# Two-layer attention model with Sinkhorn mixing, gating and low-rank feed-forward

A Trainium2 kernel in Tile, and a series of changes to it. Each change is traced through the code, then its result is given.

The kernel runs two batches of 1024 rows through a first attention layer with Sinkhorn-mixed residuals, then a causal second layer of eight head groups per batch with a gated low-rank feed-forward. Nearly every fp32 matmul operand is split into an fp16 high and low part, and `mm3` sums three passes in PSUM; ScalarE, VectorE and GpSimd do normalisation, softmax and the splits, and DMA transposes build `xT` and `PT`. Working tiles come from tagged slots, and PSUM is divided into three `pp`, four `s` and one `av` tile of 512 fp32 each, which are the eight 2 KiB banks that the Trainium skill's page "PSUM — Partial Sum Buffer" gives. `layer1_attn` walks 16 groups of 32 row steps, and after each `row_step` runs the functions that `fill` lists for that step, those from `extra` first. The framework derives all semaphores from the tile accesses, so slot counts and code order decide what can proceed.

## The inputs

The reference program's inputs, by name, type and shape:

~~~text
L0_attn_x: float32 [2, 1024, 512]
L0_attn_Wqkv: float32 [512, 384]
L0_attn_bqkv: float32 [384]
L0_attn_Wo: float32 [128, 512]
L0_attn_bo: float32 [512]
L0_ffn_W_res: float32 [16, 512]
L0_ffn_W_pre: float32 [4, 512]
L0_ffn_W_post: float32 [4, 512]
L0_ffn_H_res_base: float32 [4, 4]
L0_ffn_H_pre_base: float32 [4]
L0_ffn_H_post_base: float32 [4]
L0_ffn_gate: float32 [1]
L0_ffn_W_branch: float32 [128, 128]
L1_attn_Wq: float32 [4096, 512]
L1_attn_Wk_down: float32 [256, 512]
L1_attn_Wv_down: float32 [256, 512]
L1_attn_Wk_up: float32 [1024, 256]
L1_attn_Wv_up: float32 [1024, 256]
L1_attn_Wo: float32 [512, 4096]
L1_ffn_weight: float32 [512, 512]
L1_ffn_lora_A: float32 [8, 512, 16]
L1_ffn_lora_B: float32 [8, 16, 512]
L1_ffn_gw1: float32 [32, 512]
L1_ffn_gb1: float32 [32]
L1_ffn_ln_gamma: float32 [32]
L1_ffn_ln_beta: float32 [32]
L1_ffn_gw2: float32 [8, 32]
L1_ffn_gb2: float32 [8]
~~~

## The kernel

This version passes the check below.

~~~python
import itertools
import math
from contextlib import ExitStack
import concourse.bass as bass
import concourse.tile as tile
from concourse import mybir
from concourse._compat import with_exitstack
F16 = mybir.dt.float16
F32 = mybir.dt.float32
AF = mybir.ActivationFunctionType
ALU = mybir.AluOpType
AX = mybir.AxisListType
PSUM = bass.MemoryType.PSUM
P = 128
S = 1024
NB = 2
NT = S // P
H = 512
NC = H // P
NH = 32
NG = 8
NEG = -1e+30
CAPACITY = 768.0
LN_EPS = 1e-5
RMS_EPS = 1.1920929e-07
FB, HB, PB, LB, XB, WB = 4, 3, 3, 3, 4, 5
QR = 32
NR = P // QR
LG = ((0, 1, 2, 3), (4, 5, 6, 7))
MP = (1, 3, 6, 7)
NP = (1, 3, 5, 7)
LP = ((0, 1, 2, 4, 5, 6, 7), (0,))
F0 = (((0, 1, 2, 3), (4, 5, 6, 7)), (range(0, 8),))
FP = ((0, 2, 0, 2, 0, 2, 0, 2), (1, 1, 1, 1, 1, 1, 1, 1))
X1 = 4
SH = 4
SK0, SKN, MX0 = 1, 120, 18
AVD, WOD = 5, 9
KVN, QN, QNN, QH = 16, 18, 24, 1
BS, BP, BV = 4, 3, 1
CQ, CV = (0, 1), (1, 0)
PSCALE = 16384.0
@with_exitstack
def tile_model(ctx: ExitStack, tc: tile.TileContext, out: bass.AP, a: dict):
    nc = tc.nc
    V, A, G = nc.vector, nc.scalar, nc.gpsimd
    const = ctx.enter_context(tc.tile_pool(name="const", bufs=1))
    sb = ctx.enter_context(tc.tile_pool(name="sb", bufs=2))
    ps = ctx.enter_context(tc.tile_pool(name="ps", bufs=2, space=PSUM))
    count = [0]
    def T(tag, shape, dt=F32, bufs=None):
        count[0] += 1
        kw = {} if bufs is None else {"bufs": bufs}
        return sb.tile(shape, dt, tag=tag, name=f"{tag}_{count[0]}", **kw)
    def C(name, shape, dt=F32):
        return const.tile(shape, dt, tag=name, name=name)
    def PP(shape=(P, 512)):
        count[0] += 1
        return ps.tile(list(shape), F32, tag="pp", name=f"pp_{count[0]}", bufs=BP)
    def bc(ap, axis, n):
        return ap.unsqueeze(axis).to_broadcast(
            [*ap.shape[:axis], n, *ap.shape[axis:]])
    PASSES = ((0, 0), (0, 1), (1, 0))
    def mm3(dst, pairs):
        n = len(pairs)
        for i, (lhs, rhs) in enumerate(pairs):
            for j, (l, r) in enumerate(PASSES):
                nc.tensor.matmul(dst, lhs(l), rhs(r),
                                 start=(i == 0 and j == 0),
                                 stop=(i == n - 1 and j == 2))
    def split_pool(stage, hl_hi, hl_lo, scale):
        G.tensor_scalar(stage, stage, scale, 1.0, ALU.mult, ALU.mult)
        G.tensor_scalar(hl_hi, stage, 1.0, 1.0, ALU.mult, ALU.mult)
        G.tensor_tensor(hl_lo, stage, hl_hi, ALU.subtract)
    def split_dve(src, hl_hi, hl_lo, scale):
        V.tensor_scalar(hl_hi, src, scale, None, ALU.mult)
        V.scalar_tensor_tensor(hl_lo, src, scale, hl_hi, ALU.mult, ALU.subtract)
    def evac(src, hl_hi, hl_lo, scale):
        A.activation(hl_hi, src, AF.Copy, scale=scale)
        return V.scalar_tensor_tensor(hl_lo, src, scale, hl_hi, ALU.mult, ALU.subtract)
    A.preload_act_table_set("natural_log_exp_and_others")
    mask = C("mask", [P, 512], mybir.dt.bfloat16)
    G.memset(mask, 0.0)
    G.affine_select(mask[:, 512 - QR:512], mask[:, 512 - QR:512], [[-4, QR]],
                    ALU.is_ge, NEG, base=0, channel_multiplier=1)
    ones = C("ones", [P, P], F16)
    G.memset(ones, 1.0)
    pm = C("pm", [P, 8])
    for e in range(8):
        G.memset(pm[:, e:e + 1], 8.0 - e)
    acc = {}
    def load_x(b):
        for t in range(NT):
            acc[b, t] = C(f"acc{b}_{t}", [P, H])
            nc.sync.dma_start(acc[b, t], a["x"][(b * NT + t) * P:(b * NT + t + 1) * P, :])
    load_x(0)
    w0 = T("cmp", [P, NC * 2 * S], F16, bufs=1)
    cut = [0]
    def part0(*shape):
        n = math.prod(shape)
        v = w0[:, cut[0]:cut[0] + n]
        cut[0] += n
        return v
    wqk0 = part0(NC, 2, 256).rearrange("p (c l n) -> p c l n", c=NC, l=2)
    wv0 = part0(NC, 2, 152).rearrange("p (c l n) -> p c l n", c=NC, l=2)
    wb0 = part0(2, P).rearrange("p (l n) -> p l n", l=2)
    wo0 = T("wo", [P, 2, H], F16, bufs=WB)
    st_v = T("P", [P, NC, 152], bufs=PB)
    nc.sync.dma_start(st_v.rearrange("p c n -> p (c n)"), a["Wvr"])
    consts = C("consts", [P, 385])
    nc.sync.dma_start(consts, a["consts"].partition_broadcast(P))
    base24, gate, gb1 = consts[:, 0:24], consts[:, 24:25], consts[:, 25:57]
    gam, bet, gb2 = consts[:, 57:89], consts[:, 89:121], consts[:, 121:129]
    gw2 = consts[:, 129:385]
    st_qk = T("P", [P, NC, 256], bufs=PB)
    nc.sync.dma_start(st_qk.rearrange("p c n -> p (c n)"), a["Wqk"])
    bqkv = C("bqkv", [P, 3])
    nc.sync.dma_start(bqkv, a["bqkv"])
    st_o = T("P", [P, 5 * P], bufs=PB)
    nc.sync.dma_start(st_o, a["Wbo"])
    bo_st = T("Q", [1, H], bufs=2)
    nc.sync.dma_start(bo_st, a["bo"].unsqueeze(0))
    bo = T("wo", [1, 2, H], F16, bufs=WB)
    row = C("row", [1, P], F16)
    G.memset(row, 32.0)
    gs = C("gs", [P, 2])
    def split_w0a():
        evac(st_v[:, :, 128:152], wv0[:, :, 0, 128:152], wv0[:, :, 1, 128:152], 256.0)
        evac(st_v[:, :, 0:128], wv0[:, :, 0, 0:128], wv0[:, :, 1, 0:128], 8.0)
    def split_w0b():
        evac(st_qk, wqk0[:, :, 0, :], wqk0[:, :, 1, :], 8.0)
        A.activation(bqkv, bqkv, AF.Copy, scale=32.0)
        split_pool(st_o[:, 0:P], wb0[:, 0], wb0[:, 1], 32.0)
        split_pool(st_o[:, P:], wo0[:, 0], wo0[:, 1], 32.0)
        split_pool(bo_st, bo[:, 0], bo[:, 1], 32.0)
        A.activation(gs[:, 1:2], gate, AF.Exp, scale=-1.0)
        V.tensor_scalar(gs[:, 0:1], gs[:, 1:2], 1.0, 4.0, ALU.add, ALU.mult)
        V.reciprocal(gs[:, 0:1], gs[:, 0:1])
        V.tensor_tensor(gs[:, 1:2], gs[:, 1:2], gs[:, 0:1], ALU.mult)
    last_pool, last_row, last_T = [None], [None], [None]
    last_hi, last_lo, last_hm = [None], [None], [None]
    def after(*insts):
        st = ExitStack()
        for i in insts:
            st.enter_context(tc.issue_after(i.ins))
        return st
    def rsqrt(y, ve, tag):
        t = T(tag, list(ve.shape), bufs=2)
        A.activation(t, ve, AF.Ln)
        A.activation(y, t, AF.Exp, scale=-0.5)
        V.tensor_tensor(t, y, y, ALU.mult)
        V.tensor_tensor(t, t, ve, ALU.mult)
        V.tensor_scalar(t, t, -0.5, 1.5, ALU.mult, ALU.add)
        V.tensor_tensor(y, y, t, ALU.mult)
    def layernorm(b, tag):
        mv = C(f"mv{tag}{b}", [P, NT, 2])
        rs = C(f"rs{tag}{b}", [P, 3, NT])
        return mv, rs
    def layernorm_tiles(b, mv, rs, ts):
        ve = T("ve", [P, NT], bufs=2)
        sl = slice(ts[0], ts[-1] + 1)
        for t in ts:
            st = T("bnst", [P, 6], bufs=2)
            V.bn_stats(st, acc[b, t])
            V.bn_aggr(mv[:, t, :], st)
        V.tensor_scalar(ve[:, sl], mv[:, sl, 1], LN_EPS, None, ALU.add)
        rsqrt(rs[:, 0, sl], ve[:, sl], "rs")
        V.tensor_scalar(rs[:, 2, sl], rs[:, 0, sl], 4.0, None, ALU.mult)
        V.scalar_tensor_tensor(rs[:, 1, sl], mv[:, sl, 0], -1.0, rs[:, 2, sl],
                               ALU.mult, ALU.mult)
    def normed_T(b, mv, rs, t, dst, pool, tags=(("f2k", FB), ("h2k", HB))):
        xn = T(tags[0][0], [P, NC, P], bufs=tags[0][1])
        xf = xn.rearrange("p c d -> p (c d)")
        hl = T(tags[1][0], [P, NC, 2, P], F16, bufs=tags[1][1])
        if pool == 2:
            A.activation(xf, acc[b, t], AF.Identity, scale=rs[:, 2, t:t + 1], bias=rs[:, 1, t:t + 1])
        elif pool:
            G.tensor_scalar(xf, acc[b, t], rs[:, 2, t:t + 1], rs[:, 1, t:t + 1], ALU.mult, ALU.add)
        else:
            V.tensor_scalar(xf, acc[b, t], rs[:, 2, t:t + 1], rs[:, 1, t:t + 1], ALU.mult, ALU.add)
        last_hi[0] = A.activation(hl[:, :, 0, :], xn, AF.Copy)
        eng = G if pool else V
        lo = eng.tensor_tensor(hl[:, :, 1, :], xn, hl[:, :, 0, :], ALU.subtract)
        (last_pool if pool else last_lo)[0] = lo
        last_T[0] = nc.sync.dma_start_transpose(dst, hl.rearrange("p c l d -> p (c l d)"))
    def proj_T(w, xT, half):
        p = PP()
        sl = slice(4 * half, 4 * half + 4)
        mm3(p, [(lambda l, c=c: w(c, l), lambda r, c=c: xT[:, sl, 2 * c + r, :])
                for c in range(NC)])
        return p
    def rows_scores(q, K, W):
        pieces = [(0, W)] if W <= 512 else [(0, W // 2), (W // 2, W // 2)]
        got = []
        for o, w in pieces:
            count[0] += 1
            pt = ps.tile([P, 512], F32, tag="s", name=f"s_{count[0]}", bufs=BS)
            mm3(pt[:, :w], [(q, lambda r: K[:, r, o:o + w])])
            got.append((o, w, pt))
        return got
    def rows_exp(pieces, causal, scale):
        W = pieces[-1][0] + pieces[-1][1]
        Pm = T("P", [P, S], bufs=PB)
        nm = T("nm", [P, 2], bufs=4)
        last = None
        for k, (o, w, pt) in enumerate(pieces):
            first = 1.0e30 if last is None else last
            if causal and o + w == W:
                last_row[0] = V.tensor_tensor_reduce(Pm[:, o:o + w], pt[:, :w], mask[:, 512 - w:],
                                       -scale, first, ALU.add, ALU.min,
                                       nm[:, k:k + 1])
            else:
                last_row[0] = V.tensor_scalar(Pm[:, o:o + w], pt[:, :w], -scale, first,
                                ALU.mult, ALU.min, accum_out=nm[:, k:k + 1])
            last = nm[:, k:k + 1]
        r = T("r", [P, 2], bufs=4)
        A.activation(Pm[:, :W], Pm[:, :W], AF.Exp, bias=last, scale=-1.0,
                     accum_out=r[:, 0:1])
        return Pm, r, W
    def rows_pad(W):
        n = -(-W // P)
        hl = T("Phl", [P, 2 * S], F16, bufs=LB)[:, :2 * n * P].rearrange("p (l k) -> p l k", l=2)
        if W < n * P:
            G.memset(hl[:, :, W:], 0.0)
        return hl
    def rows_hi(Pm, r, W, pool, hl):
        V.reciprocal(r[:, 1:2], r[:, 0:1])
        A.activation(r[:, 1:2], r[:, 1:2], AF.Copy, scale=PSCALE)
        if pool:
            A.activation(Pm[:, :W], Pm[:, :W], AF.Copy, scale=r[:, 1:2])
            A.activation(hl[:, 0, :W], Pm[:, :W], AF.Copy)
        else:
            A.activation(hl[:, 0, :W], Pm[:, :W], AF.Copy, scale=r[:, 1:2])
    def rows_lo(Pm, r, W, pool, hl, dst):
        if pool:
            G.tensor_tensor(hl[:, 1, :W], Pm[:, :W], hl[:, 0, :W], ALU.subtract)
        else:
            V.scalar_tensor_tensor(hl[:, 1, :W], Pm[:, :W], r[:, 1:2], hl[:, 0, :W],
                                   ALU.mult, ALU.subtract)
        nc.sync.dma_start_transpose(dst, hl.rearrange("p l k -> p (l k)"))
    pending = []
    def row_step(q=None, K=None, W=None, causal=None, scale=None, dst=None, pool=None):
        if q is not None:
            pieces = rows_scores(q, K, W)
        old = None
        if pending:
            old = pending.pop()
            rows_hi(*old[:5])
        if q is not None:
            pending.append((*rows_exp(pieces, causal, scale), pool, rows_pad(W), dst))
        if old:
            rows_lo(*old)
    def out_tile():
        count[0] += 1
        return ps.tile([P, 512], F32, tag="av", name=f"av_{count[0]}", bufs=BV)
    def attn_out(p, Vh, PT, nj):
        for j in range(nj):
            for k, (l, r) in enumerate(PASSES):
                nc.tensor.matmul(p, Vh(j, l), PT[:, r * nj + j].rearrange("p a b -> p (a b)"),
                                 start=(j == 0 and k == 0),
                                 stop=(j == nj - 1 and k == 2))
    SC0 = 1.0 / (math.sqrt(128.0) * 1024.0)
    logit, Hm, sk = {}, {}, {}
    def front0(b):
        mv, rs = layernorm(b, "a")
        xT = T("xT", [P, NT, 2 * NC, P], F16, bufs=1)
        for ts in F0[b]:
            layernorm_tiles(b, mv, rs, ts)
            for t in ts:
                if b == 0:
                    tags = ("wq", 4), (("h2k", HB), ("wo", WB))[t % 2]
                    normed_T(b, mv, rs, t, xT[:, t], FP[b][t], tags)
                    if t == X1:
                        with tc.issue_after(last_T[0].ins):
                            load_x(1)
                else:
                    normed_T(b, mv, rs, t, xT[:, t], FP[b][t])
            if b == 0 and ts[0] == 0:
                split_w0a()
        lead = [x[0] for x in (last_pool, last_hi, last_lo)]
        ms = T("rms", [P, NT], bufs=2)
        V.tensor_tensor(ms, rs[:, 0], rs[:, 0], ALU.mult)
        V.tensor_tensor(ms, ms, mv[:, :, 1], ALU.mult)
        V.tensor_scalar(ms, ms, RMS_EPS, None, ALU.add)
        rf = T("rf", [P, NT], bufs=2)
        rsqrt(rf, ms, "rs")
        V.tensor_scalar(rf, rf, 1.0 / 1024.0, None, ALU.mult)
        lg = C(f"lg{b}", [P, NT, 24])
        Vh = T("V", [P, NT, 2, P], F16, bufs=2)
        for t in range(NT):
            p = PP()
            mm3(p[:, :152], [(lambda l, c=c: xT[:, t, 2 * c + l, :],
                              lambda r, c=c: wv0[:, c, r, :]) for c in range(NC)])
            V.scalar_tensor_tensor(lg[:, t, :], p[:, 128:152], rf[:, t:t + 1], base24,
                                   ALU.mult, ALU.add)
            if CV[b]:
                vf = T("y", [P, P], bufs=1)
                A.activation(vf, p[:, 0:128], AF.Copy)
                A.activation(Vh[:, t, 0, :], vf, AF.Copy)
                G.tensor_tensor(Vh[:, t, 1, :], vf, Vh[:, t, 0, :], ALU.subtract)
            else:
                evac(p[:, 0:128], Vh[:, t, 0, :], Vh[:, t, 1, :], 1.0)
        logit[b] = lg
        hh = C(f"hh{b}", [P, NT, 2, 4])
        l4 = lg[:, :, 16:24].rearrange("p t (k n) -> p t k n", k=2)
        mx = T("hmx", [P, NT, 2], bufs=1)
        V.tensor_reduce(mx, l4, AX.X, ALU.max)
        V.tensor_tensor(hh, l4, bc(mx, 3, 4), ALU.subtract)
        A.activation(hh, hh, AF.Exp)
        V.tensor_reduce(mx, hh, AX.X, ALU.add)
        V.reciprocal(mx, mx)
        V.tensor_tensor(hh, hh, bc(mx, 3, 4), ALU.mult)
        V.tensor_scalar(hh[:, :, 1, :], hh[:, :, 1, :], 1.0 / 128.0, None, ALU.mult)
        if b == 0:
            with after(*lead):
                split_w0b()
        Q = T("Q", [P, 2, S], F16, bufs=2)
        K = T("K", [P, 2, S], F16, bufs=2)
        for half in range(2):
            sl = slice(512 * half, 512 * half + 512)
            for k, dst in ((0, Q), (1, K)):
                p = proj_T(lambda c, l: wqk0[:, c, l, k * P:(k + 1) * P], xT, half)
                if CQ[b]:
                    qf = T("f2k", [P, 512], bufs=FB)
                    A.activation(qf, p, AF.Identity, bias=bqkv[:, k:k + 1])
                    A.activation(dst[:, 0, sl], qf, AF.Copy)
                    G.tensor_tensor(dst[:, 1, sl], qf, dst[:, 0, sl], ALU.subtract)
                    continue
                A.activation(dst[:, 0, sl], p, AF.Identity, bias=bqkv[:, k:k + 1])
                V.scalar_tensor_tensor(dst[:, 1, sl], p, bqkv[:, k:k + 1],
                                       dst[:, 0, sl], ALU.add, ALU.subtract)
        return Q, K, Vh, xT, hh, rs
    def branch0(b, xT, hh):
        y4s = []
        for t in range(NT):
            p = PP((P, 4, P))
            for n in range(4):
                mm3(p[:, n], [(lambda l: xT[:, t, 2 * n + l, :], lambda r: wb0[:, r, :])])
            y4 = T("wq", [P, 4, P], bufs=4)
            for n in range(4):
                A.activation(y4[:, n], p[:, n], AF.Copy, scale=hh[:, t, 0, n:n + 1])
            G.tensor_tensor(y4[:, 0:2], y4[:, 0:2], y4[:, 2:4], ALU.add)
            y = T("ysum", [P, P], bufs=8)
            G.tensor_tensor(y, y4[:, 0], y4[:, 1], ALU.add)
            y4s.append(y)
        return y4s
    def branch0_add(b, t, y4, hh):
        y = y4
        y4 = T("f2k", [P, 4, P], bufs=FB)
        G.tensor_tensor(y4, bc(y, 1, 4), bc(hh[:, t, 1, :], 2, P), ALU.mult)
        af = acc[b, t]
        G.tensor_tensor(af, af, y4.rearrange("p i c -> p (i c)"), ALU.add)
    def attn0_rows(b, half, Q, K):
        PTs = []
        for i in range(4 * half, 4 * half + 4):
            if i % 2 == 0:
                PTs.append(T("PT", [P, 2 * NT, 2, P], F16, bufs=3))
            row_step(lambda l: Q[:, l, i * P:(i + 1) * P], K, S, False, SC0, PTs[-1][:, :, i % 2],
                     i in LP[b])
        row_step()
        return PTs
    def attn0_out(b, half, Vh, PTs):
        p = out_tile()
        for k in range(2):
            attn_out(p[:, 256 * k:256 * k + 256], lambda j, l: Vh[:, j, l, :], PTs[k], NT)
        ao = T("f2k", [P, 512], bufs=FB)
        bv = bqkv[:, 2:3]
        A.activation(ao, p, AF.Identity, bias=bv, scale=1.0 / PSCALE)
        hl = T("wo", [P, 2, 512], F16, bufs=WB)
        A.activation(hl[:, 0], ao, AF.Copy)
        G.tensor_tensor(hl[:, 1], ao, hl[:, 0], ALU.subtract)
        for q in range(4):
            t = 4 * half + q
            p = PP()
            for r in range(2):
                nc.tensor.matmul(p, row, bo[:, r], start=(r == 0), stop=False)
            for k, (l, r) in enumerate(PASSES):
                nc.tensor.matmul(p, hl[:, l, q * P:(q + 1) * P], wo0[:, r, :],
                                 start=False, stop=(k == 2))
            V.scalar_tensor_tensor(acc[b, t], p, 1.0 / 1024.0, acc[b, t], ALU.mult, ALU.add)
    def sinkhorn(b, lg, lo=0, hi=NT):
        ts = slice(lo, hi)
        if (b, 0) not in sk:
            for k, n in enumerate((16, 16, 16, 4, 4, 8)):
                sk[b, k] = T(f"sk{k}", [P, NT, n], bufs=1)
            Hm[b] = C(f"Hm{b}", [P, NT, 4, 4])
        Z, Kt, M = [sk[b, k][:, ts].rearrange("p t (i j) -> p t i j", j=4) for k in range(3)]
        aa, bb = sk[b, 3][:, ts], sk[b, 4][:, ts]
        h2 = sk[b, 5][:, ts].rearrange("p t (i j) -> p t i j", j=2)
        Hb = Hm[b][:, ts]
        f2 = lambda x: x.rearrange("p t i j -> p (t i) j")
        f1 = lambda x: x.rearrange("p t i -> p (t i)")
        cols = lambda x: x.rearrange("p t i j -> p t j i")
        def over_i(x):
            return bc(x, 2, 4)
        def over_j(x):
            return bc(f1(x), 2, 4)
        V.tensor_scalar(Z.rearrange("p t i j -> p t (i j)"), lg[:, ts, 0:16], 10.0, None, ALU.mult)
        yield
        V.tensor_reduce(aa, Z, AX.X, ALU.max)
        V.tensor_tensor(f2(Z), f2(Z), over_j(aa), ALU.subtract)
        A.activation(M, Z, AF.Exp)
        V.tensor_reduce(aa, M, AX.X, ALU.add)
        A.activation(aa, aa, AF.Ln)
        V.tensor_tensor(f2(Z), f2(Z), over_j(aa), ALU.subtract)
        V.tensor_reduce(bb, cols(Z), AX.X, ALU.max)
        V.tensor_tensor(Z, Z, over_i(bb), ALU.subtract)
        A.activation(M, Z, AF.Exp)
        V.tensor_reduce(bb, cols(M), AX.X, ALU.add)
        A.activation(bb, bb, AF.Ln)
        V.tensor_tensor(Z, Z, over_i(bb), ALU.subtract)
        A.activation(Kt, Z, AF.Exp)
        yield
        def sums(d, x, rows):
            if b == 0:
                V.tensor_reduce(d, x if rows else cols(x), AX.X, ALU.add)
            elif rows:
                G.tensor_tensor(h2, x[:, :, :, 0:2], x[:, :, :, 2:4], ALU.add)
                G.tensor_tensor(d, h2[:, :, :, 0], h2[:, :, :, 1], ALU.add)
            else:
                h3 = h2.rearrange("p t i j -> p t (i j)").rearrange("p t (k j) -> p t k j", k=2)
                G.tensor_tensor(h3, x[:, :, 0:2, :], x[:, :, 2:4, :], ALU.add)
                G.tensor_tensor(d, h3[:, :, 0, :], h3[:, :, 1, :], ALU.add)
            V.reciprocal(d, d)
        E = V if b == 0 else G
        x = Kt
        for it in range(1, 50):
            if x is not Kt:
                E.tensor_tensor(M, Kt, over_i(bb), ALU.mult)
            sums(aa, x, True)
            x = M
            if b == 0:
                yield
            E.tensor_tensor(f2(M), f2(Kt), over_j(aa), ALU.mult)
            sums(bb, M, False)
            if it == 25:
                A.activation(aa, aa, AF.Ln)
                A.activation(bb, bb, AF.Ln)
                V.tensor_tensor(f2(Z), f2(Z), over_j(aa), ALU.add)
                V.tensor_tensor(Z, Z, over_i(bb), ALU.add)
                A.activation(Kt, Z, AF.Exp)
                x = Kt
            yield
        V.tensor_tensor(M, M, over_i(bb), ALU.mult)
        V.tensor_scalar(Hb, M, gs[:, 0:1], None, ALU.mult)
        for n in range(4):
            last_hm[0] = V.tensor_scalar(Hb[:, :, n, n], Hb[:, :, n, n], gs[:, 1:2], None, ALU.add)
    def mix0(b, t, rs, pool):
        xr = T("xr", [P, H], bufs=XB)
        with after(t0):
            nc.sync.dma_start(xr, a["x"][(b * NT + t) * P:(b * NT + t + 1) * P, :])
        with tc.issue_after(p0.ins):
            G.tensor_scalar(xr, xr, rs[:, 2, t:t + 1], rs[:, 1, t:t + 1], ALU.mult, ALU.add)
        for j in range(NC):
            xj = xr[:, j * P:(j + 1) * P]
            if pool:
                m = T("f2k", [P, H], bufs=FB)
                for i in range(NC):
                    A.activation(m[:, i * P:(i + 1) * P], xj, AF.Copy, scale=Hm[b][:, t, i, j:j + 1])
                G.tensor_tensor(acc[b, t], acc[b, t], m, ALU.add)
                continue
            for i in range(NC):
                d = acc[b, t][:, i * P:(i + 1) * P]
                V.scalar_tensor_tensor(d, xj, Hm[b][:, t, i, j:j + 1], d, ALU.mult, ALU.add)
    SC1 = 1.0 / (math.sqrt(128.0) * 128.0)
    xT1, cmp, last_lat = {}, {}, [None]
    def lat_weights():
        wl = T("PT", [P, 4, 2, NC, P], F16, bufs=3)
        for mc in range(4):
            st = T("f2k", [P, NC, P], bufs=FB)
            nc.gpsimd.dma_start(st, a["Wlat"][mc])
            split_pool(st, wl[:, mc, 0], wl[:, mc, 1], 32.0)
        return wl
    def lat_block(b, wl, th):
        return proj_T(lambda c, l: wl[:, l, c, :], xT1[b], th)
    def lat_evac(b, mc, th, p):
        cm = cmp[b]
        for hh in range(2):
            h = 2 * mc + hh
            for par in range(2):
                src = p[hh * 64:hh * 64 + 64, :].rearrange("p (m a e) -> p e a m", a=4, e=2)[:, par]
                dst = cm[par * 64:par * 64 + 64, :, :, h * P + 64 * th:h * P + 64 * th + 64]
                last_lat[0] = evac(src, dst[:, :, 0, :], dst[:, :, 1, :], 0.125)
    def latents(b, wl=None):
        cmp[b] = T("cmp", [P, NC, 2, S], F16, bufs=1)
        if wl is not None:
            for th in range(2):
                for mc in range(4):
                    lat_evac(b, mc, th, lat_block(b, wl[:, mc], th))
            return
        for mc in range(4):
            st = T("f2k", [P, NC, P], bufs=FB)
            nc.gpsimd.dma_start(st, a["Wlat"][mc])
            w1 = T("wq", [P, 2, NC, P], F16, bufs=4)
            split_pool(st, w1[:, 0], w1[:, 1], 32.0)
            for th in range(2):
                lat_evac(b, mc, th, lat_block(b, w1, th))
    def load_w(tag, src, scale, bufs):
        st = T("f2k", [P, 512], bufs=FB)
        nc.gpsimd.dma_start(st, src)
        hl = T(tag, [P, 2, 512], F16, bufs=bufs)
        split_pool(st, hl[:, 0], hl[:, 1], scale)
        return hl
    def kv(b, g):
        got = {}
        def load():
            w = load_w(*(("wo",) if g + b == 0 else ("h2k",)), a["Wup"][g], 32.0, HB if g + b else WB)
            got["w"] = w.rearrange("p l (s c d) -> p l s c d", s=2, c=2)
            got["K"] = T("K", [P, 2, S], F16, bufs=2)
            got["V"] = T("V", [P, 2, NT, P], F16, bufs=2)
        def keys(half):
            w, K, cm = got["w"], got["K"], cmp[b]
            sl = slice(512 * half, 512 * half + 512)
            p = PP()
            mm3(p, [(lambda l, c=c: w[:, l, 0, c, :],
                     lambda r, c=c: cm[:, c, r, sl]) for c in range(2)])
            evac(p, K[:, 0, sl], K[:, 1, sl], 1.0 / 64.0)
        def values(half):
            w, Vh, cm = got["w"], got["V"], cmp[b]
            p = PP((P, 4, P))
            for q in range(4):
                t = 4 * half + q
                mm3(p[:, q], [(lambda l, c=c: cm[:, 2 + c, l, t * P:(t + 1) * P],
                               lambda r, c=c: w[:, r, 1, c, :]) for c in range(2)])
            sl = slice(4 * half, 4 * half + 4)
            evac(p, Vh[:, 0, sl], Vh[:, 1, sl], 1.0 / 64.0)
        fs = [load] + [lambda f=f, h=h: f(h) for f in (keys, values) for h in range(2)]
        return got, fs
    def qproj(b, w, Q, hh, half):
        p = proj_T(lambda c, l: w[:, l, c, :], xT1[b], half)
        evac(p, Q[:, 0, :, hh], Q[:, 1, :, hh], 0.125)
    def wo_block(b, t, ao, wos, last):
        p = PP()
        mm3(p, [(lambda l, h=h: ao[:, l, :, h],
                 lambda r, h=h: wos[h][:, r, :]) for h in range(4)])
        V.scalar_tensor_tensor(acc[b, t], p, 1.0 / 256.0, acc[b, t], ALU.mult, ALU.add)
        if last:
            nc.scalar.dma_start(out[(b * NT + t) * P:(b * NT + t + 1) * P, :], acc[b, t])
    def group_av(Vh, PT, c, k, p):
        attn_out(p[:, 256 * k:256 * k + 256], lambda j, l: Vh[:, l, j, :], PT, c + 1)
        if k == 0:
            return None
        ao = T("ao", [P, 2, P, 4], F16, bufs=2)
        hi, lo = [ao[:, l].rearrange("p q h -> p (q h)") for l in range(2)]
        evac(p, hi, lo, 1.0 / PSCALE)
        return ao
    qw = {}
    def load_q(g, hh):
        n = 4 * (g % NG) + hh
        qw[g, hh] = load_w("wq", a["Wq"][n], 32.0, 4).rearrange("p l (c d) -> p l c d", c=NC)
    def layer1_attn(kv0, start, extra):
        N, NS = NB * NG, S // QR
        fill = {}
        def at(g, s, f):
            g, s = g + s // NS, s % NS
            fill.setdefault((g, s), []).append(f)
        kvs, Qs, PTs, avs, aos, wos = [{} for _ in range(6)]
        def q_unit(g, u):
            half, hh = divmod(u, 4)
            if hh == 0:
                Qs[g, half] = T("Q", [P, 2, S // 2, 4], F16, bufs=2)
            qproj(g // NG, qw[g, hh], Qs[g, half], hh, half)
        def load_wo(g, hh):
            n = 4 * (g % NG) + hh
            wos[g, hh] = load_w("wo", a["WoT"][n * P:(n + 1) * P, :], 32.0, WB)
        def av(g, c, k):
            if k == 0:
                avs[g, c] = out_tile()
            aos[g, c] = group_av(kvs[g]["V"], PTs[g, 2 * c + k], c, k, avs[g, c])
        def wo(g, c):
            wo_block(g // NG, c, aos[g, c], [wos[g, h] for h in range(4)], g % NG == NG - 1)
        kvs[0], fs = kv0
        for f in fs[1:]:
            f()
        for u in range(4):
            q_unit(0, u)
        start()
        for hh in range(4):
            load_wo(0, hh)
        for g in range(N):
            if g + 1 < N:
                new = (g + 1) % NG == 0
                kvs[g + 1], fs = kv((g + 1) // NG, (g + 1) % NG)
                for k, f in enumerate(fs):
                    at(g, KVN + 2 * k if new else 1 + 4 * k, f)
                for hh in range(4):
                    at(g, 6 + 4 * hh, lambda g=g, hh=hh: load_q(g + 1, hh))
                for u in range(4):
                    at(g, QNN + 2 * u if new else QN + 4 * u, lambda g=g, u=u: q_unit(g + 1, u))
                for hh in range(4):
                    at(g, 34 + 2 * hh, lambda g=g, hh=hh: load_wo(g + 1, hh))
            for u in range(4):
                at(g, QH + 3 * u, lambda g=g, u=u: q_unit(g, 4 + u))
            for c in range(NT):
                for k in range(2):
                    at(g, 4 * c + 2 * k + AVD, lambda g=g, c=c, k=k: av(g, c, k))
                at(g, 4 * c + WOD, lambda g=g, c=c: wo(g, c))
        for k, fs in extra.items():
            fill[k] = fs + fill.get(k, [])
        for g in range(N + 1):
            for s in range(NS):
                if g < N:
                    c, r = divmod(s, NR)
                    if r % 2 == 0:
                        PTs[g, s // 2] = T("PT", [P, 2 * (c + 1), 2, P], F16, bufs=3)
                    Qt, q0 = Qs[g, s // (NS // 2)], s % (NS // 2) * QR
                    row_step(lambda l: Qt[:, l, q0:q0 + QR].rearrange("p q h -> p (q h)"),
                             kvs[g]["K"], QR * (s + 1), True, SC1, PTs[g, s // 2][:, :, r % 2], False)
                elif pending:
                    row_step()
                for f in fill.pop((g, s), []):
                    f()
        assert not fill, sorted(fill)
    ohs, wts = {}, {}
    def gating_w():
        st = T("f2k", [P, NC, 32], bufs=FB)
        nc.gpsimd.dma_start(st, a["gw1T"])
        hl = C("gw1", [P, NC, 2, 32], F16)
        split_dve(st, hl[:, :, 0, :], hl[:, :, 1, :], 32.0)
        return hl
    def gating(b, gw1, xts):
        p = PP((P, NT, 32))
        for t in range(NT):
            xt = xts(t)
            mm3(p[:, t], [(lambda l, c=c: xt[:, 2 * c + l, :],
                           lambda r, c=c: gw1[:, c, r, :]) for c in range(NC)])
        h = T("f2k", [P, NT, 32], bufs=FB)
        sq = T("f2k", [P, NT, 32], bufs=FB)
        m = T("gm", [P, NT], bufs=1)
        rs = T("grs", [P, NT], bufs=1)
        V.scalar_tensor_tensor(h, p, 1.0 / 128.0, bc(gb1, 1, NT), ALU.mult, ALU.add)
        V.tensor_reduce(m, h, AX.X, ALU.add)
        V.tensor_scalar(m, m, 1.0 / 32.0, None, ALU.mult)
        V.tensor_tensor(h, h, bc(m, 2, 32), ALU.subtract)
        V.tensor_tensor(sq, h, h, ALU.mult)
        V.tensor_reduce(m, sq, AX.X, ALU.add)
        V.tensor_scalar(m, m, 1.0 / 32.0, LN_EPS, ALU.mult, ALU.add)
        rsqrt(rs, m, "rs")
        V.tensor_tensor(h, h, bc(rs, 2, 32), ALU.mult)
        V.tensor_tensor(h, h, bc(gam, 1, NT), ALU.mult)
        V.tensor_tensor(h, h, bc(bet, 1, NT), ALU.add)
        V.tensor_scalar(h, h, 0.0, None, ALU.max)
        gt = T("gt", [P, NT, 8], bufs=1)
        for e in range(8):
            V.tensor_tensor(sq, h, bc(gw2[:, e * 32:(e + 1) * 32], 1, NT), ALU.mult)
            V.tensor_reduce(gt[:, :, e], sq, AX.X, ALU.add)
        V.tensor_tensor(gt, gt, bc(gb2, 1, NT), ALU.add)
        oh = C(f"oh{b}", [P, NT, 2, 8])
        tv = T("tv", [P, 2, NT], bufs=1)
        eq = T("eq", [P, NT, 8], bufs=1)
        for k in range(2):
            V.tensor_reduce(tv[:, k], gt, AX.X, ALU.max)
            V.tensor_tensor(eq, gt, bc(tv[:, k], 2, 8), ALU.is_equal)
            V.tensor_tensor(eq, eq, bc(pm, 1, NT), ALU.mult)
            V.tensor_reduce(m, eq, AX.X, ALU.max)
            V.tensor_tensor(oh[:, :, k, :], eq, bc(m, 2, 8), ALU.is_equal)
            if k == 0:
                V.scalar_tensor_tensor(gt, oh[:, :, 0, :], NEG, gt, ALU.mult, ALU.add)
        tg = C(f"tg{b}", [P, 2, NT])
        V.tensor_tensor(tg[:, 1], tv[:, 1], tv[:, 0], ALU.subtract)
        A.activation(tg[:, 1], tg[:, 1], AF.Exp)
        V.tensor_scalar(m, tg[:, 1], 1.0, None, ALU.add)
        V.reciprocal(tg[:, 0], m)
        V.tensor_tensor(tg[:, 1], tg[:, 1], tg[:, 0], ALU.mult)
        cs = T("cs", [P, 16], bufs=2)
        V.tensor_reduce(cs, oh.rearrange("p t k e -> p (k e) t"), AX.X, ALU.add)
        ch = C(f"ch{b}", [P, 16], F16)
        V.tensor_copy(ch, cs)
        ohs[b] = (oh, tg, ch)
    def weights_of():
        p = PP()
        for b in range(NB):
            nc.tensor.matmul(p[:, :16], ones, ohs[b][2], start=(b == 0), stop=(b == NB - 1))
        al = C("al", [P, 16])
        V.tensor_scalar(al, p[:, :16], CAPACITY, None, ALU.is_le)
        for b in range(NB):
            oh, tg, _ = ohs[b]
            w = C(f"wt{b}", [P, NT, 8])
            u = T("wtu", [P, NT, 8], bufs=1)
            for k, d in ((0, w), (1, u)):
                V.tensor_tensor(d, oh[:, :, k, :], bc(tg[:, k], 2, 8), ALU.mult)
                V.tensor_tensor(d, d, bc(al[:, 8 * k:8 * k + 8], 1, NT), ALU.mult)
            V.tensor_tensor(w, w, u, ALU.add)
            wts[b] = w
    ffw = {}
    def ffn_w():
        w = T("cmp", [P, 6, 2, H], F16, bufs=1)
        parts = [(a["WmT"][c * P:(c + 1) * P, :], 64.0) for c in range(NC)]
        parts += [(a["loraA"], 4.0), (a["loraB"], 16.0)]
        for k, (src, scale) in enumerate(parts):
            st = T("f2k", [P, H], bufs=FB)
            nc.gpsimd.dma_start(st, src)
            split_pool(st, w[:, k, 0], w[:, k, 1], scale)
            ffw["ABCDEF"[k]] = w[:, k]
    def ffn_block(b, t):
        xT = xT1[b]
        pa = PP()
        la = ffw["E"].rearrange("p l (c d) -> p l c d", c=NC)
        mm3(pa[:, :P], [(lambda l, c=c: xT[:, t, 2 * c + l, :],
                         lambda r, c=c: la[:, r, c, :]) for c in range(NC)])
        tw = T("tw", [P, 8, 16], bufs=1)
        V.scalar_tensor_tensor(tw, pa[:, :P].rearrange("p (e r) -> p e r", r=16), 1.0 / 16.0,
                               bc(wts[b][:, t, :], 2, 16), ALU.mult, ALU.mult)
        hl = T("twhl", [P, 2, P], F16, bufs=1)
        split_dve(tw.rearrange("p e r -> p (e r)"), hl[:, 0], hl[:, 1], 1.0)
        tT = T("twT", [P, 2, P], F16, bufs=1)
        nc.sync.dma_start_transpose(tT, hl.rearrange("p l d -> p (l d)"))
        p = PP()
        mm3(p, [(lambda l, c=c: xT[:, t, 2 * c + l, :],
                 lambda r, c=c: ffw["ABCD"[c]][:, r, :]) for c in range(NC)]
            + [(lambda l: tT[:, l, :], lambda r: ffw["F"][:, r, :])])
        V.scalar_tensor_tensor(acc[b, t], p, 1.0 / 256.0, acc[b, t], ALU.mult, ALU.add)
    f0, ln1 = {}, {}
    f0[0] = front0(0)
    p0, t0 = last_pool[0], last_T[0]
    for _ in itertools.zip_longest(*[sinkhorn(0, logit[0], lo, lo + SH)
                                     for lo in range(0, NT, SH)]):
        pass
    hm0 = last_hm[0]
    with tc.issue_after(last_pool[0].ins):
        wl = lat_weights()
    y4s = branch0(0, *f0[0][3:5])
    for t in range(NT):
        branch0_add(0, t, y4s[t], f0[0][4])
    for half in range(2):
        attn0_out(0, half, f0[0][2], attn0_rows(0, half, *f0[0][:2]))
    f0[1] = front0(1)
    y4s = branch0(1, *f0[1][3:5])
    def attn0_1():
        for half in range(2):
            with after(hm0):
                PT = attn0_rows(1, half, *f0[1][:2])
            attn0_out(1, half, f0[1][2], PT)
    def new_xT(b):
        xT1[b] = T("xT", [P, NT, 2 * NC, P], F16, bufs=1)
    def xT_tile(b, t, pool):
        normed_T(b, *ln1[b], t, xT1[b][:, t], pool)
    def tile_of(b, t):
        d = T("h2k", [P, 2 * NC, P], F16, bufs=HB)
        normed_T(b, *ln1[b], t, d, True)
        return d
    for hh in range(4):
        load_q(0, hh)
    kv0 = kv(0, 0)
    kv0[1][0]()
    new_xT(0)
    ln1[0] = layernorm(0, "b")
    for k, ts in enumerate(LG):
        for t in ts:
            mix0(0, t, f0[0][5], t in MP)
        layernorm_tiles(0, *ln1[0], ts)
        for t in ts:
            xT_tile(0, t, t in NP)
    latents(0, wl)
    gw1 = gating_w()
    chain = sinkhorn(1, logit[1])
    with tc.issue_after(last_lat[0].ins):
        next(chain)
    def late_norm():
        ln1[1] = layernorm(1, "b")
        layernorm_tiles(1, *ln1[1], range(NT))
    extra = {}
    def put(h, s, f):
        s += NT * h
        extra.setdefault((s // (S // QR), s % (S // QR)), []).append(f)
    def chain_step():
        with tc.issue_after(last_row[0].ins):
            next(chain, None)
    for k in range(51):
        put(0, SK0 + k * SKN // 51, chain_step)
    for t in range(NT):
        put(MX0, 4 * t, lambda t=t: mix0(1, t, f0[1][5], True))
    for t in range(NT):
        put(1, 2 * t, lambda t=t: branch0_add(1, t, y4s[t], f0[1][4]))
    put(MX0 + 4, 1, late_norm)
    put(2, 0, lambda: gating(0, gw1, lambda t: xT1[0][:, t]))
    put(MX0 + 6, 0, lambda: gating(1, gw1, lambda t: tile_of(1, t)))
    put(MX0 + 8, 0, weights_of)
    put(28, 11, lambda: new_xT(1))
    for t in range(NT):
        put(28, 11 + t // 2, lambda t=t: xT_tile(1, t, t % 2 == 1))
    put(28, 15, lambda: latents(1))
    put(26, 2, ffn_w)
    put(58, 2, ffn_w)
    for t in range(NT):
        put(26, 8 + t, lambda t=t: ffn_block(0, t))
        put(60, 2 * t, lambda t=t: ffn_block(1, t))
    layer1_attn(kv0, attn0_1, extra)
def kernel(**inputs):
    import numpy as np
    import concourse.bacc as bacc
    from concourse.bass_utils import run_bass_kernel_spmd
    g = {k: np.asarray(v) for k, v in inputs.items()}
    c = np.ascontiguousarray
    kd = g["L1_attn_Wk_down"].reshape(NG, 32, H)
    vd = g["L1_attn_Wv_down"].reshape(NG, 32, H)
    lat = np.concatenate([kd, vd], axis=1).reshape(4, P, NC, P)
    res = np.concatenate([g["L0_ffn_W_res"], g["L0_ffn_W_pre"], g["L0_ffn_W_post"]]).T
    up = np.stack([g["L1_attn_Wk_up"].reshape(NG, P, 2, P),
                   g["L1_attn_Wv_up"].reshape(NG, P, 2, P)])
    arrays = {
        "x": g["L0_attn_x"].reshape(NB * S, H),
        "Wvr": np.concatenate([g["L0_attn_Wqkv"][:, 256:384], res], axis=1)
        .reshape(NC, P, 152).transpose(1, 0, 2).reshape(P, -1),
        "Wqk": g["L0_attn_Wqkv"][:, 0:256].reshape(NC, P, 256).transpose(1, 0, 2).reshape(P, -1),
        "bqkv": g["L0_attn_bqkv"].reshape(3, P).T,
        "Wbo": np.concatenate([g["L0_ffn_W_branch"], g["L0_attn_Wo"]], axis=1),
        "bo": g["L0_attn_bo"],
        "consts": np.concatenate([g[n].reshape(-1) for n in (
            "L0_ffn_H_res_base", "L0_ffn_H_pre_base", "L0_ffn_H_post_base", "L0_ffn_gate",
            "L1_ffn_gb1", "L1_ffn_ln_gamma", "L1_ffn_ln_beta", "L1_ffn_gb2", "L1_ffn_gw2")]),
        "Wq": g["L1_attn_Wq"].reshape(NH, P, NC, P).transpose(0, 3, 2, 1).reshape(NH, P, H),
        "Wlat": lat.transpose(0, 3, 2, 1),
        "Wup": up.transpose(1, 4, 0, 3, 2).reshape(NG, P, H),
        "WoT": g["L1_attn_Wo"].T,
        "WmT": g["L1_ffn_weight"].T,
        "loraA": g["L1_ffn_lora_A"].transpose(1, 0, 2).reshape(NC, P, P).transpose(1, 0, 2).reshape(P, H),
        "loraB": g["L1_ffn_lora_B"].reshape(P, H),
        "gw1T": g["L1_ffn_gw1"].reshape(32, NC, P).transpose(2, 1, 0),
    }
    nc = bacc.Bacc("TRN2", target_bir_lowering=False, num_devices=1)
    feed, aps = {}, {}
    for name, v in arrays.items():
        feed[f"in_{name}"] = c(v)
        aps[name] = nc.dram_tensor(f"in_{name}", feed[f"in_{name}"].shape, F32,
                                   kind="ExternalInput").ap()
    out = nc.dram_tensor("out_0", (NB * S, H), F32, kind="ExternalOutput").ap()
    with tile.TileContext(nc, schedule_with_timeline_sim=True) as tc:
        tile_model(tc, out, aps)
    r = run_bass_kernel_spmd(nc, [feed], core_ids=[0])
    return r.results[0]["out_0"].reshape(NB, S, H)
~~~

## The check

Each version is built for the chip and then run in the instruction-level simulator with its race detector on. The run must end, and the outputs must be finite and agree with the reference within bounds. A version can fail by a data race (a PSUM bank conflict among them), a semaphore race, a deadlock, NaN or inf, wrong values, a read of memory that it has not written, or a refusal by the build. The simulator fills memory that was never written with NaN and refuses most reads of bytes that still belong to an earlier tile. Tile gives a tile its slot at its first write; tiles of one tag take their slots in the order in which the code first writes them, while other ready work may be reordered; a deadlock over slots is found when the kernel is built.

## Change 1, to the kernel above

~~~diff
--- before.py
+++ after.py
@@ -23,7 +23,7 @@
 CAPACITY = 768.0
 LN_EPS = 1e-5
 RMS_EPS = 1.1920929e-07
-FB, HB, PB, LB, XB, WB = 4, 3, 3, 3, 4, 5
+FB, HB, PB, LB, XB = 4, 3, 3, 3, 2
 QR = 32
 NR = P // QR
 LG = ((0, 1, 2, 3), (4, 5, 6, 7))
@@ -104,7 +104,7 @@
     wqk0 = part0(NC, 2, 256).rearrange("p (c l n) -> p c l n", c=NC, l=2)
     wv0 = part0(NC, 2, 152).rearrange("p (c l n) -> p c l n", c=NC, l=2)
     wb0 = part0(2, P).rearrange("p (l n) -> p l n", l=2)
-    wo0 = T("wo", [P, 2, H], F16, bufs=WB)
+    wo0 = T("wo", [P, 2, H], F16, bufs=6)
     st_v = T("P", [P, NC, 152], bufs=PB)
     nc.sync.dma_start(st_v.rearrange("p c n -> p (c n)"), a["Wvr"])
     consts = C("consts", [P, 385])
@@ -120,7 +120,7 @@
     nc.sync.dma_start(st_o, a["Wbo"])
     bo_st = T("Q", [1, H], bufs=2)
     nc.sync.dma_start(bo_st, a["bo"].unsqueeze(0))
-    bo = T("wo", [1, 2, H], F16, bufs=WB)
+    bo = T("wo", [1, 2, H], F16, bufs=6)
     row = C("row", [1, P], F16)
     G.memset(row, 32.0)
     gs = C("gs", [P, 2])
@@ -268,7 +268,7 @@
             layernorm_tiles(b, mv, rs, ts)
             for t in ts:
                 if b == 0:
-                    tags = ("wq", 4), (("h2k", HB), ("wo", WB))[t % 2]
+                    tags = ("wq", 4), (("h2k", HB), ("wo", 6))[t % 2]
                     normed_T(b, mv, rs, t, xT[:, t], FP[b][t], tags)
                     if t == X1:
                         with tc.issue_after(last_T[0].ins):
@@ -294,7 +294,7 @@
             V.scalar_tensor_tensor(lg[:, t, :], p[:, 128:152], rf[:, t:t + 1], base24,
                                    ALU.mult, ALU.add)
             if CV[b]:
-                vf = T("y", [P, P], bufs=1)
+                vf = T("y", [P, P], bufs=2)
                 A.activation(vf, p[:, 0:128], AF.Copy)
                 A.activation(Vh[:, t, 0, :], vf, AF.Copy)
                 G.tensor_tensor(Vh[:, t, 1, :], vf, Vh[:, t, 0, :], ALU.subtract)
@@ -366,7 +366,7 @@
         ao = T("f2k", [P, 512], bufs=FB)
         bv = bqkv[:, 2:3]
         A.activation(ao, p, AF.Identity, bias=bv, scale=1.0 / PSCALE)
-        hl = T("wo", [P, 2, 512], F16, bufs=WB)
+        hl = T("wo", [P, 2, 512], F16, bufs=6)
         A.activation(hl[:, 0], ao, AF.Copy)
         G.tensor_tensor(hl[:, 1], ao, hl[:, 0], ALU.subtract)
         for q in range(4):
@@ -504,7 +504,7 @@
     def kv(b, g):
         got = {}
         def load():
-            w = load_w(*(("wo",) if g + b == 0 else ("h2k",)), a["Wup"][g], 32.0, HB if g + b else WB)
+            w = load_w("h2k", a["Wup"][g], 32.0, HB)
             got["w"] = w.rearrange("p l (s c d) -> p l s c d", s=2, c=2)
             got["K"] = T("K", [P, 2, S], F16, bufs=2)
             got["V"] = T("V", [P, 2, NT, P], F16, bufs=2)
@@ -544,34 +544,33 @@
         hi, lo = [ao[:, l].rearrange("p q h -> p (q h)") for l in range(2)]
         evac(p, hi, lo, 1.0 / PSCALE)
         return ao
-    qw = {}
-    def load_q(g, hh):
-        n = 4 * (g % NG) + hh
-        qw[g, hh] = load_w("wq", a["Wq"][n], 32.0, 4).rearrange("p l (c d) -> p l c d", c=NC)
-    def layer1_attn(kv0, start, extra):
+    def layer1_attn(start, extra):
         N, NS = NB * NG, S // QR
         fill = {}
         def at(g, s, f):
             g, s = g + s // NS, s % NS
             fill.setdefault((g, s), []).append(f)
-        kvs, Qs, PTs, avs, aos, wos = [{} for _ in range(6)]
+        kvs, Qs, PTs, aos, wos, qw = {}, {}, {}, {}, {}, {}
+        def load_q(g, hh):
+            n = 4 * (g % NG) + hh
+            qw[g, hh] = load_w("wq", a["Wq"][n], 32.0, 4).rearrange("p l (c d) -> p l c d", c=NC)
         def q_unit(g, u):
             half, hh = divmod(u, 4)
             if hh == 0:
-                Qs[g, half] = T("Q", [P, 2, S // 2, 4], F16, bufs=2)
+                Qs[g, half] = T("Q", [P, 2, S // QR // 2, 4, QR], F16, bufs=3)
             qproj(g // NG, qw[g, hh], Qs[g, half], hh, half)
         def load_wo(g, hh):
             n = 4 * (g % NG) + hh
-            wos[g, hh] = load_w("wo", a["WoT"][n * P:(n + 1) * P, :], 32.0, WB)
-        def av(g, c, k):
-            if k == 0:
-                avs[g, c] = out_tile()
-            aos[g, c] = group_av(kvs[g]["V"], PTs[g, 2 * c + k], c, k, avs[g, c])
+            wos[g, hh] = load_w("wo", a["WoT"][n * P:(n + 1) * P, :], 32.0, 6)
+        def av(g, c):
+            aos[g, c] = group_av(kvs[g]["V"], PTs[g, c], c)
         def wo(g, c):
             wo_block(g // NG, c, aos[g, c], [wos[g, h] for h in range(4)], g % NG == NG - 1)
-        kvs[0], fs = kv0
-        for f in fs[1:]:
+        kvs[0], fs = kv(0, 0)
+        for f in fs:
             f()
+        for hh in range(4):
+            load_q(0, hh)
         for u in range(4):
             q_unit(0, u)
         start()
@@ -698,12 +697,12 @@
         la = ffw["E"].rearrange("p l (c d) -> p l c d", c=NC)
         mm3(pa[:, :P], [(lambda l, c=c: xT[:, t, 2 * c + l, :],
                          lambda r, c=c: la[:, r, c, :]) for c in range(NC)])
-        tw = T("tw", [P, 8, 16], bufs=1)
+        tw = T("tw", [P, 8, 16], bufs=2)
         V.scalar_tensor_tensor(tw, pa[:, :P].rearrange("p (e r) -> p e r", r=16), 1.0 / 16.0,
                                bc(wts[b][:, t, :], 2, 16), ALU.mult, ALU.mult)
-        hl = T("twhl", [P, 2, P], F16, bufs=1)
+        hl = T("twhl", [P, 2, P], F16, bufs=2)
         split_dve(tw.rearrange("p e r -> p (e r)"), hl[:, 0], hl[:, 1], 1.0)
-        tT = T("twT", [P, 2, P], F16, bufs=1)
+        tT = T("twT", [P, 2, P], F16, bufs=2)
         nc.sync.dma_start_transpose(tT, hl.rearrange("p l d -> p (l d)"))
         p = PP()
         mm3(p, [(lambda l, c=c: xT[:, t, 2 * c + l, :],
@@ -739,10 +738,6 @@
         d = T("h2k", [P, 2 * NC, P], F16, bufs=HB)
         normed_T(b, *ln1[b], t, d, True)
         return d
-    for hh in range(4):
-        load_q(0, hh)
-    kv0 = kv(0, 0)
-    kv0[1][0]()
     new_xT(0)
     ln1[0] = layernorm(0, "b")
     for k, ts in enumerate(LG):
@@ -752,6 +747,9 @@
         for t in ts:
             xT_tile(0, t, t in NP)
     latents(0, wl)
+    with tc.issue_after(last_pool[0].ins):
+        for t in range(NT):
+            branch0_add(1, t, y4s[t], f0[1][4])
     gw1 = gating_w()
     chain = sinkhorn(1, logit[1])
     with tc.issue_after(last_lat[0].ins):
@@ -770,8 +768,6 @@
         put(0, SK0 + k * SKN // 51, chain_step)
     for t in range(NT):
         put(MX0, 4 * t, lambda t=t: mix0(1, t, f0[1][5], True))
-    for t in range(NT):
-        put(1, 2 * t, lambda t=t: branch0_add(1, t, y4s[t], f0[1][4]))
     put(MX0 + 4, 1, late_norm)
     put(2, 0, lambda: gating(0, gw1, lambda t: xT1[0][:, t]))
     put(MX0 + 6, 0, lambda: gating(1, gw1, lambda t: tile_of(1, t)))
@@ -785,7 +781,7 @@
     for t in range(NT):
         put(26, 8 + t, lambda t=t: ffn_block(0, t))
         put(60, 2 * t, lambda t=t: ffn_block(1, t))
-    layer1_attn(kv0, attn0_1, extra)
+    layer1_attn(attn0_1, extra)
 def kernel(**inputs):
     import numpy as np
     import concourse.bacc as bacc
~~~

The change resizes several tags (`xr`, `wo`, `y`, `tw`, `twhl`, `twT`), loads the first group's `Wup` and `Wq` inside `layer1_attn`, moves `branch0_add(1, ...)` ahead of it, gives layer 1's `Q` tile a trailing `QR` axis and three slots, and redefines `av`. Two things are to be checked: whether `av` and `group_av` receive the arguments they declare, and whether `qproj` and `row_step` index `Q` in its new shape.

`av(g, c)` now declares two parameters, while the `fill` lambda still calls `av(g, c, k)` with three. Inside it, `group_av(kvs[g]["V"], PTs[g, c], c)` passes three arguments to `def group_av(Vh, PT, c, k, p)`, which takes five. Both are faults, but the first `av` call runs at step 5 of group 0, in the loop that ends `layer1_attn`.

`Q` has shape [128, 2, 16, 4, 32], so `Q[:, 0, :, hh]` in `qproj` is [128, 16, 32], which has the same 512 elements per partition as `p`. The query slice `Qt[:, l, q0:q0 + QR]` asks for 32 entries of an axis of 16, and `"p q h -> p (q h)"` names three axes where four would be left. This is met later too, because `q_unit` creates its tile before it calls `qproj`.

That creation decides. `bo_st = T("Q", [1, H], bufs=2)` and `Q = T("Q", [P, 2, S], F16, bufs=2)` in `front0` have already given the tag two slots. Tiles of one tag in a pool share one set of slots, so `T("Q", [P, 2, S // QR // 2, 4, QR], F16, bufs=3)` contradicts a fixed count, and the build stops at `q_unit(0, 0)`.

Verdict: the build refuses it.

Result: the version was refused by the build.

~~~text
AssertionError: In a pool, same tags must have the same bufs, align_bytes and offset, but bufs 3 != 2 or align_bytes 32 != 32 or offset None != None for Q
  line 784, in tile_model: layer1_attn(attn0_1, extra)
  line 575, in layer1_attn: q_unit(0, u)
  line 560, in q_unit: Qs[g, half] = T("Q", [P, 2, S // QR // 2, 4, QR], F16, bufs=3)
  line 54, in T: return sb.tile(shape, dt, tag=tag, name=f"{tag}_{count[0]}", **kw)
~~~

## Change 2, to the kernel above

~~~diff
--- before.py
+++ after.py
@@ -23,7 +23,7 @@
 CAPACITY = 768.0
 LN_EPS = 1e-5
 RMS_EPS = 1.1920929e-07
-FB, HB, PB, LB, XB, WB = 4, 3, 3, 3, 4, 5
+FB, HB, PB, LB, XB = 4, 3, 3, 3, 2
 QR = 32
 NR = P // QR
 LG = ((0, 1, 2, 3), (4, 5, 6, 7))
@@ -104,7 +104,7 @@
     wqk0 = part0(NC, 2, 256).rearrange("p (c l n) -> p c l n", c=NC, l=2)
     wv0 = part0(NC, 2, 152).rearrange("p (c l n) -> p c l n", c=NC, l=2)
     wb0 = part0(2, P).rearrange("p (l n) -> p l n", l=2)
-    wo0 = T("wo", [P, 2, H], F16, bufs=WB)
+    wo0 = T("wo", [P, 2, H], F16, bufs=6)
     st_v = T("P", [P, NC, 152], bufs=PB)
     nc.sync.dma_start(st_v.rearrange("p c n -> p (c n)"), a["Wvr"])
     consts = C("consts", [P, 385])
@@ -120,7 +120,7 @@
     nc.sync.dma_start(st_o, a["Wbo"])
     bo_st = T("Q", [1, H], bufs=2)
     nc.sync.dma_start(bo_st, a["bo"].unsqueeze(0))
-    bo = T("wo", [1, 2, H], F16, bufs=WB)
+    bo = T("wo", [1, 2, H], F16, bufs=6)
     row = C("row", [1, P], F16)
     G.memset(row, 32.0)
     gs = C("gs", [P, 2])
@@ -268,7 +268,7 @@
             layernorm_tiles(b, mv, rs, ts)
             for t in ts:
                 if b == 0:
-                    tags = ("wq", 4), (("h2k", HB), ("wo", WB))[t % 2]
+                    tags = ("wq", 4), (("h2k", HB), ("wo", 6))[t % 2]
                     normed_T(b, mv, rs, t, xT[:, t], FP[b][t], tags)
                     if t == X1:
                         with tc.issue_after(last_T[0].ins):
@@ -294,7 +294,7 @@
             V.scalar_tensor_tensor(lg[:, t, :], p[:, 128:152], rf[:, t:t + 1], base24,
                                    ALU.mult, ALU.add)
             if CV[b]:
-                vf = T("y", [P, P], bufs=1)
+                vf = T("y", [P, P], bufs=2)
                 A.activation(vf, p[:, 0:128], AF.Copy)
                 A.activation(Vh[:, t, 0, :], vf, AF.Copy)
                 G.tensor_tensor(Vh[:, t, 1, :], vf, Vh[:, t, 0, :], ALU.subtract)
@@ -366,7 +366,7 @@
         ao = T("f2k", [P, 512], bufs=FB)
         bv = bqkv[:, 2:3]
         A.activation(ao, p, AF.Identity, bias=bv, scale=1.0 / PSCALE)
-        hl = T("wo", [P, 2, 512], F16, bufs=WB)
+        hl = T("wo", [P, 2, 512], F16, bufs=6)
         A.activation(hl[:, 0], ao, AF.Copy)
         G.tensor_tensor(hl[:, 1], ao, hl[:, 0], ALU.subtract)
         for q in range(4):
@@ -504,7 +504,7 @@
     def kv(b, g):
         got = {}
         def load():
-            w = load_w(*(("wo",) if g + b == 0 else ("h2k",)), a["Wup"][g], 32.0, HB if g + b else WB)
+            w = load_w("h2k", a["Wup"][g], 32.0, HB)
             got["w"] = w.rearrange("p l (s c d) -> p l s c d", s=2, c=2)
             got["K"] = T("K", [P, 2, S], F16, bufs=2)
             got["V"] = T("V", [P, 2, NT, P], F16, bufs=2)
@@ -544,17 +544,16 @@
         hi, lo = [ao[:, l].rearrange("p q h -> p (q h)") for l in range(2)]
         evac(p, hi, lo, 1.0 / PSCALE)
         return ao
-    qw = {}
-    def load_q(g, hh):
-        n = 4 * (g % NG) + hh
-        qw[g, hh] = load_w("wq", a["Wq"][n], 32.0, 4).rearrange("p l (c d) -> p l c d", c=NC)
-    def layer1_attn(kv0, start, extra):
+    def layer1_attn(start, extra):
         N, NS = NB * NG, S // QR
         fill = {}
         def at(g, s, f):
             g, s = g + s // NS, s % NS
             fill.setdefault((g, s), []).append(f)
-        kvs, Qs, PTs, avs, aos, wos = [{} for _ in range(6)]
+        kvs, Qs, PTs, avs, aos, wos, qw = [{} for _ in range(7)]
+        def load_q(g, hh):
+            n = 4 * (g % NG) + hh
+            qw[g, hh] = load_w("wq", a["Wq"][n], 32.0, 4).rearrange("p l (c d) -> p l c d", c=NC)
         def q_unit(g, u):
             half, hh = divmod(u, 4)
             if hh == 0:
@@ -562,16 +561,18 @@
             qproj(g // NG, qw[g, hh], Qs[g, half], hh, half)
         def load_wo(g, hh):
             n = 4 * (g % NG) + hh
-            wos[g, hh] = load_w("wo", a["WoT"][n * P:(n + 1) * P, :], 32.0, WB)
+            wos[g, hh] = load_w("wo", a["WoT"][n * P:(n + 1) * P, :], 32.0, 6)
         def av(g, c, k):
             if k == 0:
                 avs[g, c] = out_tile()
             aos[g, c] = group_av(kvs[g]["V"], PTs[g, 2 * c + k], c, k, avs[g, c])
         def wo(g, c):
             wo_block(g // NG, c, aos[g, c], [wos[g, h] for h in range(4)], g % NG == NG - 1)
-        kvs[0], fs = kv0
-        for f in fs[1:]:
+        kvs[0], fs = kv(0, 0)
+        for f in fs:
             f()
+        for hh in range(4):
+            load_q(0, hh)
         for u in range(4):
             q_unit(0, u)
         start()
@@ -698,12 +699,12 @@
         la = ffw["E"].rearrange("p l (c d) -> p l c d", c=NC)
         mm3(pa[:, :P], [(lambda l, c=c: xT[:, t, 2 * c + l, :],
                          lambda r, c=c: la[:, r, c, :]) for c in range(NC)])
-        tw = T("tw", [P, 8, 16], bufs=1)
+        tw = T("tw", [P, 8, 16], bufs=2)
         V.scalar_tensor_tensor(tw, pa[:, :P].rearrange("p (e r) -> p e r", r=16), 1.0 / 16.0,
                                bc(wts[b][:, t, :], 2, 16), ALU.mult, ALU.mult)
-        hl = T("twhl", [P, 2, P], F16, bufs=1)
+        hl = T("twhl", [P, 2, P], F16, bufs=2)
         split_dve(tw.rearrange("p e r -> p (e r)"), hl[:, 0], hl[:, 1], 1.0)
-        tT = T("twT", [P, 2, P], F16, bufs=1)
+        tT = T("twT", [P, 2, P], F16, bufs=2)
         nc.sync.dma_start_transpose(tT, hl.rearrange("p l d -> p (l d)"))
         p = PP()
         mm3(p, [(lambda l, c=c: xT[:, t, 2 * c + l, :],
@@ -739,10 +740,6 @@
         d = T("h2k", [P, 2 * NC, P], F16, bufs=HB)
         normed_T(b, *ln1[b], t, d, True)
         return d
-    for hh in range(4):
-        load_q(0, hh)
-    kv0 = kv(0, 0)
-    kv0[1][0]()
     new_xT(0)
     ln1[0] = layernorm(0, "b")
     for k, ts in enumerate(LG):
@@ -752,6 +749,9 @@
         for t in ts:
             xT_tile(0, t, t in NP)
     latents(0, wl)
+    with tc.issue_after(last_pool[0].ins):
+        for t in range(NT):
+            branch0_add(1, t, y4s[t], f0[1][4])
     gw1 = gating_w()
     chain = sinkhorn(1, logit[1])
     with tc.issue_after(last_lat[0].ins):
@@ -770,8 +770,6 @@
         put(0, SK0 + k * SKN // 51, chain_step)
     for t in range(NT):
         put(MX0, 4 * t, lambda t=t: mix0(1, t, f0[1][5], True))
-    for t in range(NT):
-        put(1, 2 * t, lambda t=t: branch0_add(1, t, y4s[t], f0[1][4]))
     put(MX0 + 4, 1, late_norm)
     put(2, 0, lambda: gating(0, gw1, lambda t: xT1[0][:, t]))
     put(MX0 + 6, 0, lambda: gating(1, gw1, lambda t: tile_of(1, t)))
@@ -785,7 +783,7 @@
     for t in range(NT):
         put(26, 8 + t, lambda t=t: ffn_block(0, t))
         put(60, 2 * t, lambda t=t: ffn_block(1, t))
-    layer1_attn(kv0, attn0_1, extra)
+    layer1_attn(attn0_1, extra)
 def kernel(**inputs):
     import numpy as np
     import concourse.bacc as bacc
~~~

The change resizes `xr`, `wo` and four small tags, moves the first group's `kv` and `load_q` loads into `layer1_attn`, and traces `branch0_add(1, ...)` right after `latents(0, wl)`. Two things are to be checked: whether the first group's `h2k` and `wq` tiles can get slots at their new place, and whether `branch0_add` updates `acc[1, t]` only after every read by `front0(1)`.

`HB` is 3, and the eight `h2k` tiles just ahead of the new `kv(0, 0)` load belong to `xT_tile(0, t, t in NP)`. Each is last read by its transpose into `xT1[0]`. The one `xT` slot was held by `front0(1)`'s tile, whose readers end in `branch0(1, ...)`, earlier in the code, so the transposes run and a slot frees for `Wup`. The four `wq` slots were last used by `y4` tiles of `branch0(1, ...)`, each finished by `G.tensor_tensor(y, y4[:, 0], y4[:, 1], ALU.add)`. The four `load_q(0, hh)` tiles fit. They are last read at steps 1, 4, 7 and 10, and `load_q(1, hh)` stands at 6, 10, 14 and 18.

`front0(1)` reads `acc[1, t]` in `V.bn_stats(st, acc[b, t])` and in `normed_T`, all traced before `branch0_add(1, ...)`. That function writes the same tile, so the tracked write-after-read dependence holds it behind those reads. `y4s` already names batch 1's eight sums. `attn0_out` and `mix0` only add to `acc[1, t]`, and `late_norm` reads it after them, so the total is unchanged but for rounding. Two fewer `xr` tiles of 2 KiB per partition make room for one more `wo` tile of 2 KiB and one more 512-byte tile of each of the four small tags.

Verdict: it passes the check.

Result: the version passed the check.

## Change 3, on top of change 2

~~~diff
--- before.py
+++ after.py
@@ -774,10 +774,10 @@
     put(2, 0, lambda: gating(0, gw1, lambda t: xT1[0][:, t]))
     put(MX0 + 6, 0, lambda: gating(1, gw1, lambda t: tile_of(1, t)))
     put(MX0 + 8, 0, weights_of)
-    put(28, 11, lambda: new_xT(1))
+    put(28, 0, lambda: new_xT(1))
     for t in range(NT):
-        put(28, 11 + t // 2, lambda t=t: xT_tile(1, t, t % 2 == 1))
-    put(28, 15, lambda: latents(1))
+        put(28, t // 2, lambda t=t: xT_tile(1, t, t % 2 == 1))
+    put(28, 6, lambda: latents(1))
     put(26, 2, ffn_w)
     put(58, 2, ffn_w)
     for t in range(NT):
~~~

The change moves `new_xT(1)` and the start of the `xT_tile(1, ...)` calls from step 11 to step 0 of group 7, and `latents(1)` from step 15 to step 6. Two things are to be checked: whether group 7's `q_unit` reads of `xT1[0]` can finish before `xT1[1]` needs the one `xT` slot, and whether the `wq` and `pp` tiles of `latents(1)` can be first written in code order.

`put(28, 0, ...)` is step 0 of group 7, and `xT` has one slot, held by `xT1[0]`. Its last readers are `q_unit(7, 4 + u)` at steps 1, 4, 7 and 10, because `qproj` takes `xT1[7 // NG]`. The transposes of `xT_tile(1, t, ...)` wait for all four. Meanwhile the `h2k` tiles of t = 0, 1, 2 fill three slots and t = 3 waits for one. The `f2k` tiles of t = 3 to 6 fill four slots, and t = 7 waits.

`latents(1)` at step 6 writes eight `pp` tiles, and each one's matmuls read `xT1[1]`. Its `w1` tiles in `wq` also need an `f2k` staging tile, which stands behind t = 7's. Tiles of one tag are first written in code order, so the `pp` tiles of `q_unit` at steps 7 and 10 come after those eight. The eight wait for `xT1[1]`, which waits for the `xT` slot, which waits for those two `q_unit` calls. `wo(7, 0)` at step 9 queues behind the same `pp` tiles, so both `ao` slots fill and then the one `av` slot. The circle is closed.

Verdict: it deadlocks.

Result: the version deadlocked.

~~~text
DeadlockException: Deadlock detected!
Tile xT_2307_12917 (needed by I-12923, InstDmaTransposeAnt from kernel.py::185) is waiting for a slot of tag 'xT' of pool 'sb' (bufs=1); all of that tag's slots are held by xT_247_2143.
Tile h2k_2320_12953 (needed by I-12955, InstActivation from kernel.py::181) is waiting for a slot of tag 'h2k' of pool 'sb' (bufs=3); all of that tag's slots are held by h2k_2309_12919, h2k_2311_12925, h2k_2318_12947.
Tile f2k_2344_13069 (needed by I-13071, InstTensorScalarPtr from kernel.py::178) is waiting for a slot of tag 'f2k' of pool 'sb' (bufs=4); all of that tag's slots are held by f2k_2319_12952, f2k_2331_13030, f2k_2333_13036, f2k_2342_13063.
[cut]
~~~

## Change 4, on top of change 2

~~~diff
--- before.py
+++ after.py
@@ -587,7 +587,7 @@
                 for hh in range(4):
                     at(g, 6 + 4 * hh, lambda g=g, hh=hh: load_q(g + 1, hh))
                 for u in range(4):
-                    at(g, QNN + 2 * u if new else QN + 4 * u, lambda g=g, u=u: q_unit(g + 1, u))
+                    at(g, QN + 4 * u, lambda g=g, u=u: q_unit(g + 1, u))
                 for hh in range(4):
                     at(g, 34 + 2 * hh, lambda g=g, hh=hh: load_wo(g + 1, hh))
             for u in range(4):
~~~

The change places the `q_unit(g + 1, u)` calls at steps `QN + 4 * u` for every group, where the group that starts the second batch formerly used `QNN + 2 * u`. Two things are to be checked: whether `xT1[1]` and each `qw[8, hh]` are written in code order before the `q_unit` that reads them, and whether `Qs[7, 0]` has had its last read when `Qs[8, 0]` takes a `Q` slot.

The calls `q_unit(8, u)` now stand at steps 18, 22, 26 and 30 of group 7, and `qproj` takes `xT1[8 // NG]`, which is `xT1[1]`. `put(28, 11 + t // 2, ...)` writes its eight parts at steps 11 to 14. `load_q(8, hh)` stands at steps 6, 10, 14 and 18, and at step 18 it is registered ahead of `q_unit(8, 0)`. Of the four `wq` slots, `qw[8, 0]` to `qw[8, 2]` hold three. The `w1` tiles of `latents(1)` at step 15 pass in turn through the fourth, last used at step 10, and `qw[8, 3]` takes it next. Every operand precedes its reader.

The `Q` tag has two slots, used by `Qs[7, 0]` and `Qs[7, 1]`. `Qs[g, s // (NS // 2)]` divides by 16, so the score matmuls of step 15 read `Qs[7, 0]` last. The `pp` tiles of `wo(7, 0)` and `wo(7, 1)`, which keep `av` and `PT` moving, stand at steps 9 and 13, ahead of `q_unit(8, 0)`'s. The slot therefore frees for `Qs[8, 0]` without depending on a moved call.

Verdict: it passes the check.

Result: the version passed the check.
